# Mamba decay factors from a DRAM broadcast with per-partition ScalarE scales, plus regrouped score matmuls and PSUM banks

A Trainium2 kernel in Tile, reviewed for correctness before it was run.

## The reference

~~~python
import numpy as np
import jax
import jax.numpy as jnp
def _softmax(x, axis=-1):
    return jax.nn.softmax(x, axis=axis)
def _gelu(x):
    return jax.nn.gelu(x, approximate=True)
def _silu(x):
    return jax.nn.silu(x)
def _sigmoid(x):
    return jax.nn.sigmoid(x)
def _layernorm(x, axis=-1, eps=1e-05):
    m = jnp.mean(x, axis=axis, keepdims=True)
    v = jnp.var(x, axis=axis, keepdims=True)
    return (x - m) / jnp.sqrt(v + eps)
def _scatter_add(tgt, idx, src, axis=0):
    return tgt.at[idx].add(src)
def _segment_sum(src, seg, n):
    return jax.ops.segment_sum(src, seg, n)
kernel_name = 'mk_hybrid_d1_jaxref_r4_f501b4'
def setup_inputs(seed: int=0):
    np.random.seed(seed)
    _w = jnp.asarray
    def _L0_attn_a_setup():
        import jax, jax.numpy as jnp
        import numpy as np
        D_MODEL = 256
        D_STATE = 16
        DT_RANK = 64
        DT_MIN = 0.001
        DT_MAX = 0.1
        key = jax.random.key(seed)
        ks = jax.random.split(key, 7)
        B, S = (2, 512)
        return {'x': jax.random.normal(ks[0], (B, S, D_MODEL), jnp.float32), 'w_in': jax.random.normal(ks[1], (D_MODEL, D_MODEL), jnp.float32) / np.sqrt(D_MODEL).astype(np.float32), 'w_x': jax.random.normal(ks[2], (D_MODEL, DT_RANK + 2 * D_STATE), jnp.float32) / np.sqrt(D_MODEL).astype(np.float32), 'w_dt': jax.random.normal(ks[3], (DT_RANK, D_MODEL), jnp.float32) / np.sqrt(DT_RANK).astype(np.float32), 'b_dt': jnp.zeros((D_MODEL,), jnp.float32), 'A_log': jax.random.normal(ks[5], (D_MODEL, D_STATE), jnp.float32) * 0.5, 'Dp': jax.random.normal(ks[6], (D_MODEL,), jnp.float32)}
    _L0_attn_a_in = _L0_attn_a_setup()
    def _L0_attn_b_setup():
        import jax, jax.numpy as jnp
        import numpy as np
        from jax import lax
        N_EMBD = 256
        N_HEAD = 16
        HEAD_DIM = N_EMBD // N_HEAD
        EPS = 1e-06
        B, T = (4, 512)
        def _feature_map(x):
            return jax.nn.elu(x) + 1.0
        key = jax.random.key(seed)
        ks = jax.random.split(key, 5)
        scale = 1.0 / np.sqrt(N_EMBD)
        return {'x': jax.random.normal(ks[0], (B, T, N_EMBD), jnp.float32), 'W_attn': jax.random.normal(ks[1], (N_EMBD, 3 * N_EMBD), jnp.float32) * scale, 'b_attn': jax.random.normal(ks[2], (3 * N_EMBD,), jnp.float32) * 0.01, 'W_proj': jax.random.normal(ks[3], (N_EMBD, N_EMBD), jnp.float32) * scale, 'b_proj': jax.random.normal(ks[4], (N_EMBD,), jnp.float32) * 0.01}
    _L0_attn_b_in = _L0_attn_b_setup()
    def _L0_ffn_setup():
        import jax, jax.numpy as jnp
        import numpy as np
        BLOCK = 16
        _GRID = jnp.array([0.0, 0.5, 1.0, 1.5, 2.0, 3.0, 4.0, 6.0], dtype=jnp.float32)
        _MID = jnp.array([0.25, 0.75, 1.25, 1.75, 2.5, 3.5, 5.0], dtype=jnp.float32)
        def fp4_quant_dequant(x):
            shape = x.shape
            xb = x.reshape(shape[:-1] + (shape[-1] // BLOCK, BLOCK))
            scale = jnp.max(jnp.abs(xb), axis=-1, keepdims=True) / 6.0
            scale = jnp.maximum(scale, jnp.float32(1e-12))
            xn = xb / scale
            idx = jnp.searchsorted(_MID, jnp.abs(xn))
            q = _GRID[idx] * jnp.sign(xn) * scale
            return q.reshape(shape)
        def fp4_linear(x, w):
            xq = fp4_quant_dequant(x)
            wq = fp4_quant_dequant(w)
            return jnp.einsum('bsk,nk->bsn', xq, wq)
        key = jax.random.key(seed)
        k1, k2, k3, k4 = jax.random.split(key, 4)
        H, I = (256, 704)
        x = jax.random.normal(k1, (4, 1024, H), dtype=jnp.float32)
        w_gate = jax.random.normal(k2, (I, H), dtype=jnp.float32) * 0.02
        w_up = jax.random.normal(k3, (I, H), dtype=jnp.float32) * 0.02
        w_down = jax.random.normal(k4, (H, I), dtype=jnp.float32) * 0.02
        return {'x': x, 'w_gate': w_gate, 'w_up': w_up, 'w_down': w_down}
    _L0_ffn_in = _L0_ffn_setup()
    _d = {'L0_attn_a_x': _L0_attn_a_in['x'], 'L0_attn_a_w_in': _L0_attn_a_in['w_in'], 'L0_attn_a_w_x': _L0_attn_a_in['w_x'], 'L0_attn_a_w_dt': _L0_attn_a_in['w_dt'], 'L0_attn_a_b_dt': _L0_attn_a_in['b_dt'], 'L0_attn_a_A_log': _L0_attn_a_in['A_log'], 'L0_attn_a_Dp': _L0_attn_a_in['Dp'], 'L0_attn_b_W_attn': _L0_attn_b_in['W_attn'], 'L0_attn_b_b_attn': _L0_attn_b_in['b_attn'], 'L0_attn_b_W_proj': _L0_attn_b_in['W_proj'], 'L0_attn_b_b_proj': _L0_attn_b_in['b_proj'], 'L0_ffn_w_gate': _L0_ffn_in['w_gate'], 'L0_ffn_w_up': _L0_ffn_in['w_up'], 'L0_ffn_w_down': _L0_ffn_in['w_down']}
    _x0 = _d['L0_attn_a_x']
    _d['L0_attn_a_x'] = jax.random.normal(jax.random.fold_in(jax.random.key(seed), 1), (16, 512, 256), dtype=_x0.dtype)
    del _x0
    return _d
def reference(L0_attn_a_x, L0_attn_a_w_in, L0_attn_a_w_x, L0_attn_a_w_dt, L0_attn_a_b_dt, L0_attn_a_A_log, L0_attn_a_Dp, L0_attn_b_W_attn, L0_attn_b_b_attn, L0_attn_b_W_proj, L0_attn_b_b_proj, L0_ffn_w_gate, L0_ffn_w_up, L0_ffn_w_down):
    def _L0_attn_a_ref(x, w_in, w_x, w_dt, b_dt, A_log, Dp):
        import jax, jax.numpy as jnp
        import numpy as np
        D_MODEL = 256
        D_STATE = 16
        DT_RANK = 64
        DT_MIN = 0.001
        DT_MAX = 0.1
        x_in = jnp.einsum('bsd,de->bse', x, w_in)
        proj = jnp.einsum('bsd,dp->bsp', x_in, w_x)
        dt_low, Bm, Cm = jnp.split(proj, [DT_RANK, DT_RANK + D_STATE], axis=-1)
        dt = jax.nn.softplus(jnp.einsum('bsr,rd->bsd', dt_low, w_dt) + b_dt) * (DT_MAX - DT_MIN) + DT_MIN
        A = -jnp.exp(A_log)
        b, s, d = x.shape
        h0 = jnp.zeros((b, d, D_STATE), x.dtype)
        dt_tm = jnp.swapaxes(dt, 0, 1)
        u_tm = jnp.swapaxes(x_in, 0, 1)
        B_tm = jnp.swapaxes(Bm, 0, 1)
        C_tm = jnp.swapaxes(Cm, 0, 1)
        def step(h, inp):
            dtt, ut, bt, ct = inp
            dA = dtt[:, :, None] * A
            barA = jnp.exp(dA)
            inp_term = jnp.einsum('bdn,bn,bd->bn', dA, bt, ut)
            h = barA * h + inp_term[:, None, :]
            y = jnp.einsum('bdn,bn->bd', h, ct) + Dp * ut
            return (h, y)
        _, ys = jax.lax.scan(step, h0, (dt_tm, u_tm, B_tm, C_tm))
        return jnp.swapaxes(ys, 0, 1)
    def _L0_attn_b_ref(x, W_attn, b_attn, W_proj, b_proj):
        import jax, jax.numpy as jnp
        import numpy as np
        from jax import lax
        N_EMBD = 256
        N_HEAD = 16
        HEAD_DIM = N_EMBD // N_HEAD
        EPS = 1e-06
        B, T = (4, 512)
        def _feature_map(x):
            return jax.nn.elu(x) + 1.0
        Bb, Tt, C = x.shape
        qkv = x @ W_attn + b_attn
        q, k, v = jnp.split(qkv, 3, axis=-1)
        def to_heads(t):
            return t.reshape(Bb, Tt, N_HEAD, HEAD_DIM).transpose(1, 0, 2, 3)
        q = _feature_map(to_heads(q))
        k = _feature_map(to_heads(k))
        v = to_heads(v)
        def step(carry, inp):
            kv, ksum = carry
            qt, kt, vt = inp
            kv = kv + kt[..., :, None] * vt[..., None, :]
            ksum = ksum + kt
            num = jnp.einsum('bhi,bhij->bhj', qt, kv)
            den = jnp.einsum('bhi,bhi->bh', qt, ksum)[..., None] + EPS
            return ((kv, ksum), num / den)
        init = (jnp.zeros((Bb, N_HEAD, HEAD_DIM, HEAD_DIM), x.dtype), jnp.zeros((Bb, N_HEAD, HEAD_DIM), x.dtype))
        _, y = lax.scan(step, init, (q, k, v))
        y = y.transpose(1, 0, 2, 3).reshape(Bb, Tt, C)
        return y @ W_proj + b_proj
    def _L0_ffn_ref(x, w_gate, w_up, w_down):
        import jax, jax.numpy as jnp
        import numpy as np
        BLOCK = 16
        _GRID = jnp.array([0.0, 0.5, 1.0, 1.5, 2.0, 3.0, 4.0, 6.0], dtype=jnp.float32)
        _MID = jnp.array([0.25, 0.75, 1.25, 1.75, 2.5, 3.5, 5.0], dtype=jnp.float32)
        def fp4_quant_dequant(x):
            shape = x.shape
            xb = x.reshape(shape[:-1] + (shape[-1] // BLOCK, BLOCK))
            scale = jnp.max(jnp.abs(xb), axis=-1, keepdims=True) / 6.0
            scale = jnp.maximum(scale, jnp.float32(1e-12))
            xn = xb / scale
            idx = jnp.searchsorted(_MID, jnp.abs(xn))
            q = _GRID[idx] * jnp.sign(xn) * scale
            return q.reshape(shape)
        def fp4_linear(x, w):
            xq = fp4_quant_dequant(x)
            wq = fp4_quant_dequant(w)
            return jnp.einsum('bsk,nk->bsn', xq, wq)
        gate = fp4_linear(x, w_gate)
        y = fp4_linear(x, w_up)
        h = jax.nn.silu(gate) * y
        return fp4_linear(h, w_down)
    x = L0_attn_a_x
    x = x + _L0_attn_a_ref(_layernorm(x, axis=-1), L0_attn_a_w_in, L0_attn_a_w_x, L0_attn_a_w_dt, L0_attn_a_b_dt, L0_attn_a_A_log, L0_attn_a_Dp)
    x = x + _L0_ffn_ref(_layernorm(x, axis=-1), L0_ffn_w_gate, L0_ffn_w_up, L0_ffn_w_down)
    x = x + _L0_attn_b_ref(_layernorm(x, axis=-1), L0_attn_b_W_attn, L0_attn_b_b_attn, L0_attn_b_W_proj, L0_attn_b_b_proj)
    x = x + _L0_ffn_ref(_layernorm(x, axis=-1), L0_ffn_w_gate, L0_ffn_w_up, L0_ffn_w_down)
    return x
_drawn_inputs = setup_inputs
def setup_inputs(seed=0):
    import zlib
    import numpy as np
    out = dict(_drawn_inputs(seed))
    spreads = {'L0_attn_a_b_dt': (0.0, 0.1)}
    factors = {'L0_attn_b_W_attn': 8.0,
     'L0_attn_b_b_attn': 8.0,
     'L0_attn_b_W_proj': 8.0,
     'L0_attn_b_b_proj': 8.0,
     'L0_ffn_w_gate': 8.0,
     'L0_ffn_w_up': 8.0,
     'L0_ffn_w_down': 8.0}
    for name, (base, spread) in spreads.items():
        noise = np.random.default_rng([zlib.crc32(name.encode()), seed]).standard_normal(out[name].shape)
        drawn = base * np.exp(spread * noise) if base else spread * noise
        out[name] = jnp.asarray(drawn.astype(out[name].dtype))
    for name, factor in factors.items():
        out[name] = (out[name] * factor).astype(out[name].dtype)
    return out
~~~

## The kernel before

This version passed the check below.

~~~python
import math
from contextlib import ExitStack
import concourse.bass as bass
import concourse.tile as tile
from concourse import mybir
from concourse.bass import ts
from concourse.masks import make_identity
from concourse._compat import with_exitstack
F32 = mybir.dt.float32
BF16 = mybir.dt.bfloat16
AF = mybir.ActivationFunctionType
ALU = mybir.AluOpType
AX = mybir.AxisListType
PSUM = bass.MemoryType.PSUM
P = 128
BLK = 16
STEP = 4194304.0
FLOOR = 8389632.0
TWELFTH = 0.08333334
@with_exitstack
def kernel_body(
    ctx: ExitStack,
    tc: tile.TileContext,
    x: bass.AP,
    w_in: bass.AP,
    w_x: bass.AP,
    w_dt: bass.AP,
    b_dt: bass.AP,
    a_log: bass.AP,
    d_skip: bass.AP,
    w_attn: bass.AP,
    b_attn: bass.AP,
    w_proj: bass.AP,
    b_proj: bass.AP,
    w_gate: bass.AP,
    w_up: bass.AP,
    w_down: bass.AP,
    out: bass.AP,
):
    nc = tc.nc
    B, S, D = x.shape
    NS = a_log.shape[1]
    R = w_dt.shape[0]
    FF = w_gate.shape[0]
    NH = 16
    HD = D // NH
    NC = S // P
    ND = D // P
    NR = (FF + P - 1) // P
    HF = FF // 2
    HB = P // HD
    G8 = P // NS
    NBAR = 2
    NV = 3
    DT_MIN, DT_MAX = 0.001, 0.1
    LN_EPS, DEN_EPS = 1e-5, 1e-6
    const = ctx.enter_context(tc.tile_pool(name="const", bufs=1))
    ps = ctx.enter_context(tc.tile_pool(name="ps", bufs=5, space=PSUM))
    ps_y = ctx.enter_context(tc.tile_pool(name="ps_y", bufs=1, space=PSUM))
    ps_a = ctx.enter_context(tc.tile_pool(name="ps_a", bufs=1, space=PSUM))
    state = {"bar": 0, "v": 0}
    def bank(name):
        return ps.tile([P, 512], F32, tag="bank", name=name)
    ident = const.tile([P, P], F32, name="ident")
    make_identity(nc, ident)
    ones = const.tile([P, P], F32, name="ones")
    nc.gpsimd.memset(ones, 1.0)
    neg_half = const.tile([P, NC], F32, name="neg_half")
    nc.gpsimd.memset(neg_half, -0.5)
    LN_C = math.exp(-DT_MIN / (DT_MAX - DT_MIN))
    half_c = const.tile([P, 1], F32, name="half_c")
    nc.gpsimd.memset(half_c, 0.5 * LN_C)
    causal = const.tile([P, P], F32, name="causal")
    nc.gpsimd.affine_select(
        out=causal, in_=ones, compare_op=ALU.is_ge, fill=0.0, base=0,
        pattern=[[1, P]], channel_multiplier=-1,
    )
    blocks = const.tile([P, HB, HD], F32, name="blocks")
    nc.gpsimd.memset(blocks, 1.0)
    nc.gpsimd.affine_select(
        out=blocks, in_=blocks, compare_op=ALU.is_ge, fill=0.0, base=0,
        pattern=[[-HD, HB], [0, HD]], channel_multiplier=1,
    )
    nc.gpsimd.affine_select(
        out=blocks, in_=blocks, compare_op=ALU.is_ge, fill=0.0, base=HD - 1,
        pattern=[[HD, HB], [0, HD]], channel_multiplier=-1,
    )
    fold32 = const.tile([P, 32], F32, name="fold32")
    nc.vector.tensor_reduce(
        fold32, ident.rearrange("p (q c) -> p c q", c=32), AX.X, ALU.add
    )
    fold8 = const.tile([P, G8], F32, name="fold8")
    nc.vector.tensor_reduce(
        fold8, ident.rearrange("p (q c) -> p c q", c=G8), AX.X, ALU.add
    )
    red = const.tile([P, 4, 32], F32, name="red")
    nc.gpsimd.memset(red, 0.0)
    for j in range(4):
        nc.vector.tensor_copy(red[:, j, j * G8 : (j + 1) * G8], fold8)
    w_in_sb = const.tile([P, ND, D], F32, name="w_in_sb")
    nc.sync.dma_start(w_in_sb, w_in.rearrange("(k p) e -> p k e", p=P))
    w_x_v = w_x.rearrange("(k p) e -> p k e", p=P)
    w_lo_sb = const.tile([P, ND, P], F32, name="w_lo_sb")
    nc.sync.dma_start(w_lo_sb[:, :, 0:R], w_x_v[:, :, 0:R])
    nc.sync.dma_start(w_lo_sb[:, :, R : 2 * R], w_x_v[:, :, 0:R])
    w_bc_sb = const.tile([P, ND, 2 * NS], F32, name="w_bc_sb")
    nc.sync.dma_start(w_bc_sb, w_x_v[:, :, R : R + 2 * NS])
    w_b_sb = const.tile([P, ND, NS, G8], F32, name="w_b_sb")
    w_c_sb = const.tile([P, ND, NS, G8], F32, name="w_c_sb")
    for k in range(ND):
        nc.gpsimd.tensor_copy(
            w_b_sb[:, k], w_bc_sb[:, k, 0:NS].unsqueeze(2).to_broadcast([P, NS, G8])
        )
        nc.gpsimd.tensor_copy(
            w_c_sb[:, k], w_bc_sb[:, k, NS : 2 * NS].unsqueeze(2).to_broadcast([P, NS, G8])
        )
    w_dt_sb = const.tile([P, P], F32, name="w_dt_sb")
    for e in range(ND):
        nc.sync.dma_start(w_dt_sb[e * R : (e + 1) * R], w_dt[:, ts(e, P)])
    b_dt_sb = const.tile([P, ND], F32, name="b_dt_sb")
    d_sb = const.tile([P, ND], F32, name="d_sb")
    b_qk_sb = const.tile([P, 2 * ND], F32, name="b_qk_sb")
    with nc.allow_non_contiguous_dma(reason="a few small vectors, once"):
        nc.scalar.dma_start(b_dt_sb, b_dt.rearrange("(k p) -> p k", p=P))
        nc.scalar.dma_start(d_sb, d_skip.rearrange("(k p) -> p k", p=P))
        nc.scalar.dma_start(b_qk_sb, b_attn[0 : 2 * D].rearrange("(k p) -> p k", p=P))
    b_row = const.tile([1, 2, D], F32, name="b_row")
    nc.scalar.dma_start(b_row[:, 0], b_attn[2 * D : 3 * D].unsqueeze(0))
    nc.scalar.dma_start(b_row[:, 1], b_proj.unsqueeze(0))
    vpads = [const.tile([P, NH // 2, 4, HD], F32, name=f"vpad{i}") for i in range(NV)]
    for t in vpads:
        nc.gpsimd.memset(t, 0.0)
    a_sb = const.tile([P, ND, NS], F32, name="a_sb")
    nc.sync.dma_start(a_sb, a_log.rearrange("(k p) n -> p k n", p=P))
    base = const.tile([P, ND, NS], F32, name="base")
    nc.gpsimd.memset(base, math.e)
    nc.gpsimd.tensor_tensor(a_sb, base, a_sb, ALU.pow)
    nc.vector.tensor_scalar(a_sb, a_sb, -1.0, None, ALU.mult)
    a_rep = const.tile([P, ND, NS, G8], F32, name="a_rep")
    for k in range(ND):
        nc.gpsimd.tensor_copy(
            a_rep[:, k], a_sb[:, k].unsqueeze(2).to_broadcast([P, NS, G8])
        )
    spread = const.tile([P, ND, 4, NS, G8], F32, name="spread")
    for e in range(ND):
        for j in range(4):
            nc.gpsimd.tensor_tensor(
                spread[:, e, j],
                a_sb[:, e].unsqueeze(2).to_broadcast([P, NS, G8]),
                fold32[:, j * G8 : (j + 1) * G8].unsqueeze(1).to_broadcast([P, NS, G8]),
                ALU.mult,
            )
    d_diag = const.tile([P, ND, P], F32, name="d_diag")
    b_relu = const.tile([P, ND], F32, name="b_relu")
    for e in range(ND):
        nc.vector.tensor_scalar(d_diag[:, e], ident, d_sb[:, e : e + 1], None, ALU.mult)
    nc.vector.tensor_scalar(b_relu, b_dt_sb, DT_MAX - DT_MIN, None, ALU.mult)
    bars = [const.tile([P, 2, S], F32, name=f"bar{i}") for i in range(NBAR)]
    for t in bars:
        nc.gpsimd.memset(t[:, :, 0:1], 0.0)
    w_qkv_sb = const.tile([P, ND, 3 * D], F32, name="w_qkv_sb")
    nc.scalar.dma_start(w_qkv_sb, w_attn.rearrange("(k p) e -> p k e", p=P))
    w_o_sb = const.tile([P, ND, D], F32, name="w_o_sb")
    nc.scalar.dma_start(w_o_sb, w_proj.rearrange("(k p) e -> p k e", p=P))
    def fp4(pool, src, n, name):
        nb = n // BLK
        amax = pool.tile([P, nb], F32, tag="q_amax", name=f"amax_{name}")
        nc.vector.tensor_reduce(
            amax, src.rearrange("p (b k) -> p b k", k=BLK), AX.X, ALU.max,
            apply_absolute_value=True,
        )
        half = pool.tile([P, nb], F32, tag="q_half", name=f"half_{name}")
        nc.vector.tensor_scalar(half, amax, -TWELFTH, -0.5e-12, ALU.mult, ALU.min)
        inv = pool.tile([P, nb], F32, tag="q_inv", name=f"inv_{name}")
        nc.vector.reciprocal(inv, half)
        def blk(t):
            return t.rearrange("p (b k) -> p b k", k=BLK)
        v = pool.tile([P, n], F32, tag="q_v", name=f"v_{name}")
        nc.vector.tensor_tensor(
            blk(v), blk(src), inv.unsqueeze(2).to_broadcast([P, nb, BLK]), ALU.mult
        )
        big = pool.tile([P, n], BF16, tag="q_big", name=f"big_{name}")
        nc.scalar.activation(big, v, AF.Abs, scale=STEP)
        nc.vector.scalar_tensor_tensor(v, big, FLOOR, v, ALU.max, ALU.subtract)
        nc.vector.scalar_tensor_tensor(v, big, FLOOR, v, ALU.max, ALU.subtract)
        nc.vector.tensor_tensor(
            blk(src), blk(v), half.unsqueeze(2).to_broadcast([P, nb, BLK]), ALU.mult
        )
    wgT = const.tile([P, ND, FF], F32, name="wgT")
    wuT = const.tile([P, ND, FF], F32, name="wuT")
    wdT = const.tile([P, NR, D], F32, name="wdT")
    NF = FF // P
    TAIL = FF - NF * P
    with tc.tile_pool(name="prep", bufs=2) as prep:
        for w, wT, nm in ((w_gate, wgT, "g"), (w_up, wuT, "u")):
            raw = prep.tile([P, NR, D], F32, tag="raw", name=f"raw_{nm}")
            nc.sync.dma_start(
                raw[:, 0:NF, :], w[0 : NF * P, :].rearrange("(r p) d -> p r d", p=P)
            )
            if TAIL:
                nc.gpsimd.memset(raw[:, NF, :], 0.0)
                nc.sync.dma_start(raw[0:TAIL, NF, :], w[NF * P :, :])
            fp4(prep, raw.rearrange("p r d -> p (r d)"), NR * D, f"w{nm}")
            for k in range(ND):
                for r0 in range(0, NR, 4):
                    r1 = min(r0 + 4, NR)
                    width = min(r1 * P, FF) - r0 * P
                    pt = bank(f"pt_{nm}_{k}_{r0}")
                    for r in range(r0, r1):
                        nc.tensor.transpose(
                            pt[:, ts(r - r0, P)], raw[:, r, ts(k, P)], ident
                        )
                    nc.scalar.copy(wT[:, k, r0 * P : r0 * P + width], pt[:, :width])
        raw_d = prep.tile([P, ND, FF], F32, tag="raw", name="raw_d")
        nc.sync.dma_start(raw_d, w_down.rearrange("(k p) f -> p k f", p=P))
        fp4(prep, raw_d.rearrange("p k f -> p (k f)"), ND * FF, "wd")
        for r in range(NR):
            rows = min(P, FF - r * P)
            pt = bank(f"pt_d_{r}")
            for k in range(ND):
                nc.tensor.transpose(
                    pt[:rows, ts(k, P)], raw_d[:, k, r * P : r * P + rows], ident
                )
            nc.scalar.copy(wdT[:rows, r, :], pt[:rows, :D])
    xp = ctx.enter_context(tc.tile_pool(name="xp", bufs=3))
    small = ctx.enter_context(tc.tile_pool(name="small", bufs=2))
    one = ctx.enter_context(tc.tile_pool(name="one", bufs=1))
    att = ctx.enter_context(tc.tile_pool(name="att", bufs=2))
    acts = [ctx.enter_context(tc.tile_pool(name=f"act{i}", bufs=1)) for i in range(2)]
    def layernorm(i, xt, name):
        stats = small.tile(
            [P, NC, nc.vector.BN_STATS_DIM], F32, tag=f"stats{i}", name=f"st_{name}"
        )
        mv = small.tile([P, NC, nc.vector.BN_AGGR_DIM], F32, tag=f"mv{i}", name=f"mv_{name}")
        for c in range(NC):
            nc.vector.bn_stats(stats[:, c, :], xt[:, c, :])
            nc.vector.bn_aggr(mv[:, c, :], stats[:, c, :])
        var = small.tile([P, NC], F32, tag=f"var{i}", name=f"var_{name}")
        nc.vector.tensor_scalar(var, mv[:, :, 1], LN_EPS, None, ALU.add)
        rstd = small.tile([P, NC], F32, tag=f"rstd{i}", name=f"rstd_{name}")
        nc.gpsimd.tensor_tensor(rstd, var, neg_half, ALU.pow)
        xn = acts[i].tile([P, NC, D], F32, tag="xn", name=f"xn_{name}")
        for c in range(NC):
            nc.vector.tensor_scalar(
                xn[:, c, :], xt[:, c, :], mv[:, c, 0:1], rstd[:, c : c + 1],
                ALU.subtract, ALU.mult,
            )
        return xn
    def to_features(i, t, name):
        tT = acts[i].tile([P, ND, S], F32, tag="tT", name=f"tT_{name}")
        for k in range(ND):
            pt = bank(f"pt_{name}_{k}")
            for c in range(NC):
                nc.tensor.transpose(pt[:, ts(c, P)], t[:, c, ts(k, P)], ident)
            nc.scalar.copy(tT[:, k, :], pt)
        return tT
    def mamba(b, xt):
        xn = layernorm(0, xt, f"m{b}")
        yield 4
        xnT = to_features(0, xn, f"m{b}")
        yield 1
        u = one.tile([P, ND, S], F32, tag="u", name=f"u_{b}")
        for e in range(ND):
            pu = bank(f"pu_{b}_{e}")
            for k in range(ND):
                nc.tensor.matmul(
                    pu, w_in_sb[:, k, ts(e, P)], xnT[:, k, :],
                    start=(k == 0), stop=(k == ND - 1),
                )
            nc.scalar.copy(u[:, e, :], pu)
        yield 1
        def from_u(w, name):
            p = bank(f"{name}_{b}")
            for k in range(ND):
                nc.tensor.matmul(
                    p, w[:, k], u[:, k, :], start=(k == 0), stop=(k == ND - 1)
                )
            return p
        low = one.tile([P, S], F32, tag="low", name=f"low_{b}")
        nc.scalar.copy(low, from_u(w_lo_sb, "plo"))
        soft = one.tile([P, ND, S], F32, tag="soft", name=f"soft_{b}")
        dt = one.tile([P, ND, S], F32, tag="dt", name=f"dt_{b}")
        pz = [bank(f"pz_{b}_{e}") for e in range(ND)]
        for e in range(ND):
            nc.tensor.matmul(
                pz[e], w_dt_sb[e * R : (e + 1) * R], low[e * R : (e + 1) * R],
                start=True, stop=True,
            )
        for e in range(ND):
            nc.scalar.activation(soft[:, e, :], pz[e], AF.Abs, bias=b_dt_sb[:, e : e + 1])
            nc.scalar.activation(
                dt[:, e, :], pz[e], AF.Relu, bias=b_relu[:, e : e + 1], scale=DT_MAX - DT_MIN
            )
        nc.scalar.activation(soft, soft, AF.Tanh, scale=0.5)
        nc.scalar.activation(soft, soft, AF.Ln, bias=half_c, scale=0.5 * LN_C)
        nc.vector.scalar_tensor_tensor(dt, soft, DT_MIN - DT_MAX, dt, ALU.mult, ALU.add)
        yield 2
        bm = one.tile([P, S], F32, tag="bm", name=f"bm_{b}")
        nc.scalar.copy(bm, from_u(w_b_sb.rearrange("p k n i -> p k (n i)"), "pbm"))
        cm = one.tile([P, S], F32, tag="cm", name=f"cm_{b}")
        nc.scalar.copy(cm, from_u(w_c_sb.rearrange("p k n i -> p k (n i)"), "pcm"))
        dtu = one.tile([P, ND, S], F32, tag="soft", name=f"dtu_{b}")
        nc.gpsimd.tensor_tensor(dtu, dt, u, ALU.mult)
        pg = bank(f"pg_{b}")
        for k in range(ND):
            nc.tensor.matmul(
                pg, a_rep[:, k].rearrange("p n i -> p (n i)"), dtu[:, k, :],
                start=(k == 0), stop=(k == ND - 1),
            )
        inp = one.tile([P, 2, S], F32, tag="inp", name=f"inp_{b}")
        nc.vector.tensor_tensor(
            inp, bm.unsqueeze(1).to_broadcast([P, 2, S]),
            pg.unsqueeze(1).to_broadcast([P, 2, S]), ALU.mult,
        )
        yield 2
        yT = one.tile([P, ND, S], F32, tag="soft", name=f"yT_{b}")
        def decay(e, j, q0):
            da = ps_a.tile([P, 2, S], F32, tag="da", name=f"da_{b}_{e}_{j}_{q0}")
            for i in range(2):
                rows = slice(32 * (q0 + i), 32 * (q0 + i) + 32)
                nc.tensor.matmul(
                    da[:, i, :], spread[rows, e, j].rearrange("p n i -> p (n i)"),
                    dt[rows, e, :], start=True, stop=True,
                )
            bar = bars[state["bar"] % NBAR]
            state["bar"] += 1
            nc.scalar.activation(bar[:, :, 1:S], da[:, :, 1:S], AF.Exp, scale=0.5)
            nc.scalar.activation(bar[:, :, 1:S], bar[:, :, 1:S], AF.Square)
            return bar
        steps = [(e, j, q0) for e in range(ND) for j in range(4) for q0 in (0, 2)]
        ahead = decay(*steps[0])
        for at, (e, j, q0) in enumerate(steps):
            bar = ahead
            if at + 1 < len(steps):
                ahead = decay(*steps[at + 1])
            if j == 0 and q0 == 0:
                py = ps_y.tile([P, S], F32, tag="y", name=f"py_{b}_{e}")
                nc.tensor.matmul(py, d_diag[:, e], u[:, e, :], start=True, stop=False)
            h = one.tile([P, 2, S], F32, tag="hs", name=f"h_{b}_{e}_{j}_{q0}", bufs=2)
            nc.vector.tensor_tensor_scan(
                h.rearrange("p i t -> p (i t)"), bar.rearrange("p i t -> p (i t)"),
                inp.rearrange("p i t -> p (i t)"), 0.0, ALU.mult, ALU.add,
            )
            nc.vector.tensor_tensor(h, h, cm.unsqueeze(1).to_broadcast([P, 2, S]), ALU.mult)
            for i in range(2):
                rows = slice(32 * (q0 + i), 32 * (q0 + i) + 32)
                nc.tensor.matmul(
                    py[rows, :], red[:, j, :], h[:, i, :], start=False, stop=(j == 3)
                )
            if j == 3 and q0 == 2:
                nc.scalar.copy(yT[:, e, :], py)
            yield 3.5
        for c in range(0, NC, 2):
            pt = bank(f"pt_y_{b}_{c}")
            for i in range(2):
                for e in range(ND):
                    nc.tensor.transpose(
                        pt[:, ts(i * ND + e, P)], yT[:, e, ts(c + i, P)], ident
                    )
            nc.vector.tensor_tensor(
                xt[:, c : c + 2, :], xt[:, c : c + 2, :],
                pt.rearrange("p (c d) -> p c d", d=D), ALU.add,
            )
        yield 1.5
    def ffn(i, nm, xt):
        act = acts[i]
        xq = layernorm(i, xt, nm)
        yield 4
        fp4(act, xq.rearrange("p c d -> p (c d)"), NC * D, nm)
        yield 7
        xqT = to_features(i, xq, nm)
        yield 1
        def hidden(c):
            h = act.tile([P, FF], F32, tag="h", name=f"h_{nm}_{c}", bufs=2)
            for f in range(2):
                cols = ts(f, HF)
                pg = bank(f"pg_{nm}_{c}_{f}")
                pu = bank(f"pu_{nm}_{c}_{f}")
                for pw, wT in ((pg, wgT), (pu, wuT)):
                    for k in range(ND):
                        nc.tensor.matmul(
                            pw[:, :HF], xqT[:, k, ts(c, P)], wT[:, k, cols],
                            start=(k == 0), stop=(k == ND - 1),
                        )
                sg = act.tile([P, HF], F32, tag="sg", name=f"sg_{nm}_{c}_{f}", bufs=2)
                nc.scalar.activation(sg, pg[:, :HF], AF.Tanh, scale=0.5)
                nc.vector.scalar_tensor_tensor(
                    sg, sg, 1.0, pg[:, :HF], ALU.add, ALU.mult
                )
                nc.vector.scalar_tensor_tensor(
                    h[:, cols], sg, 0.5, pu[:, :HF], ALU.mult, ALU.mult
                )
                yield 1
            fp4(act, h, FF, f"{nm}_{c}")
            hs.append(h)
            yield 5
        def down(c, h):
            hqT = act.tile([P, NR, P], F32, tag="hqT", name=f"hqT_{nm}_{c}", bufs=2)
            for r0 in range(0, NR, 4):
                r1 = min(r0 + 4, NR)
                pt = bank(f"pt_h_{nm}_{c}_{r0}")
                for r in range(r0, r1):
                    rows = min(P, FF - r * P)
                    nc.tensor.transpose(
                        pt[:rows, ts(r - r0, P)], h[:, r * P : r * P + rows], ident
                    )
                full = min(r1, NF)
                nc.scalar.copy(
                    hqT[:, r0:full, :],
                    pt[:, : (full - r0) * P].rearrange("p (r t) -> p r t", t=P),
                )
                if r1 > NF:
                    nc.scalar.copy(hqT[:TAIL, NF, :], pt[:TAIL, ts(NF - r0, P)])
            po = bank(f"po_{nm}_{c}")
            for r in range(NR):
                rows = min(P, FF - r * P)
                nc.tensor.matmul(
                    po[:, :D], hqT[:rows, r, :], wdT[:rows, r, :],
                    start=(r == 0), stop=(r == NR - 1),
                )
            nc.vector.tensor_tensor(xt[:, c, :], xt[:, c, :], po[:, :D], ALU.add)
        hs = []
        yield from hidden(0)
        for c in range(NC):
            if c + 1 < NC:
                yield from hidden(c + 1)
            down(c, hs[c])
            yield 0.5
    def place(h):
        return h % 4, 2 * (h % HB // 4) + h // HB
    def attention(b, xt):
        xn = layernorm(1, xt, f"a{b}")
        yield 4
        xnT = to_features(1, xn, f"a{b}")
        yield 1
        qk = []
        for side in range(2):
            ft = att.tile([P, ND, S], F32, tag=f"qk{side}", name=f"qk_{b}_{side}", bufs=1)
            for e in range(ND):
                je = side * ND + e
                pz = bank(f"pqk_{b}_{je}")
                for k in range(ND):
                    nc.tensor.matmul(
                        pz, w_qkv_sb[:, k, ts(je, P)], xnT[:, k, :],
                        start=(k == 0), stop=(k == ND - 1),
                    )
                bias = b_qk_sb[:, je : je + 1]
                ep = att.tile([P, ND, S], F32, tag="ep", name=f"ep_{b}_{je}", bufs=1)
                nc.scalar.activation(ep[:, 0, :], pz, AF.Exp, bias=bias)
                nc.scalar.activation(ep[:, 1, :], pz, AF.Relu, bias=bias)
                nc.vector.scalar_tensor_tensor(
                    ft[:, e, :], ep[:, 0, :], 1.0, ep[:, 1, :], ALU.min, ALU.add
                )
                yield 0.7
            qk.append(ft)
        qf, kf = qk
        heads = []
        for side, ft in enumerate(qk):
            hd = att.tile([P, NH // 4, S], F32, tag=f"hd{side}", name=f"hd_{b}_{side}", bufs=1)
            for g in range(4):
                for half in range(2):
                    f0 = (g + 4 * half) * HD
                    nc.sync.dma_start(
                        hd[32 * g : 32 * g + HD, 2 * half : 2 * half + 2, :],
                        ft[f0 : f0 + HD, :, :],
                    )
            heads.append(hd)
        qh, kh = heads
        yield 1
        run = att.tile([P, ND, S], F32, tag="ep", name=f"run_{b}", bufs=1)
        for e in range(ND):
            nc.vector.tensor_tensor_scan(
                run[:, e, :], kf[:, e, :], kf[:, e, :], 0.0, ALU.add, ALU.max
            )
        nc.gpsimd.tensor_tensor(run, run, qf, ALU.mult)
        pden = bank(f"pden_{b}")
        for c in range(NC):
            for e in range(ND):
                nc.tensor.matmul(
                    pden[:, c * NH + e * HB : c * NH + (e + 1) * HB],
                    run[:, e, ts(c, P)], blocks[:, :, 0], start=True, stop=True,
                )
        den = small.tile([P, NC * NH], F32, tag="den", name=f"den_{b}")
        nc.vector.tensor_scalar(den, pden[:, : NC * NH], DEN_EPS, None, ALU.add)
        nc.vector.reciprocal(den, den)
        yield 4
        def scores(c):
            tok = ts(c, P)
            pv = bank(f"pv_{b}_{c}")
            for k in range(ND):
                nc.tensor.matmul(
                    pv[:, :D], xnT[:, k, tok], w_qkv_sb[:, k, 2 * D : 3 * D],
                    start=(k == 0), stop=False,
                )
            nc.tensor.matmul(pv[:, :D], ones[0:1, :], b_row[:, 0], start=False, stop=True)
            vp = vpads[state["v"] % NV]
            state["v"] += 1
            nc.scalar.copy(
                vp[:, :, 0:4:3, :], pv[:, :D].rearrange("p (a b i) -> p a b i", b=2, i=HD)
            )
            sm = [None] * 4
            for pair in ((0, 1), (2, 3)):
                psc = {g: bank(f"psc_{b}_{c}_{g}") for g in pair}
                for s in range(NH // 4):
                    for g in pair:
                        rows = slice(32 * g, 32 * g + HD)
                        nc.tensor.matmul(
                            psc[g][:, ts(s, P)], kh[rows, s, tok], qh[rows, s, tok],
                            start=True, stop=True,
                        )
                for g in pair:
                    sm[g] = att.tile(
                        [P, NH // 4, P], F32, tag="sm", name=f"sm_{b}_{c}_{g}", bufs=6
                    )
                    nc.vector.tensor_tensor(
                        sm[g], psc[g].rearrange("p (s t) -> p s t", t=P),
                        causal.unsqueeze(1).to_broadcast([P, NH // 4, P]), ALU.mult,
                    )
                yield 1.4
            ready.append((vp, sm))
        kv = [None]
        def attend(c, vp, sm):
            tok = ts(c, P)
            pn = bank(f"pn_{b}_{c}")[:, : ND * P].rearrange("p (e t) -> p e t", t=P)
            for e in range(ND):
                if c > 0:
                    nc.tensor.matmul(
                        pn[:, e, :], kv[0][:, e, :], qf[:, e, tok], start=(e == 0), stop=False
                    )
                for odd in range(2):
                    for q in range(4):
                        h = e * HB + 2 * q + odd
                        g, slot = place(h)
                        nc.tensor.matmul(
                            pn[32 * q : 32 * q + 32, e, :],
                            vp[:, h // 2, 2 * odd : 2 * odd + 2, :], sm[g][:, slot, :],
                            start=(c == 0 and e == 0 and odd == 0),
                            stop=(e == ND - 1 and odd == 1),
                        )
            num = att.tile([P, ND, P], F32, tag="num", name=f"num_{b}_{c}")
            nc.scalar.copy(num, pn)
            dx = att.tile([P, ND * HB, HD], F32, tag="dx", name=f"dx_{b}_{c}")
            nc.gpsimd.tensor_copy(
                dx, den[:, c * NH : (c + 1) * NH].unsqueeze(2).to_broadcast([P, NH, HD])
            )
            pr = bank(f"pr_{b}_{c}")[:, : ND * P].rearrange("p (e t) -> p e t", t=P)
            for e in range(ND):
                nc.tensor.transpose(
                    pr[:, e, :], dx[:, e * HB : (e + 1) * HB, :].rearrange("p h i -> p (h i)"),
                    ident,
                )
            yT = att.tile([P, ND, P], F32, tag="yTc", name=f"yT_{b}_{c}")
            nc.vector.tensor_tensor(yT, num, pr, ALU.mult)
            if c < NC - 1:
                pk = bank(f"pk_{b}_{c}")
                for e in range(ND):
                    nc.tensor.transpose(pk[:, ts(e, P)], kf[:, e, tok], ident)
                kt = att.tile([P, D], F32, tag="kt", name=f"kt_{b}_{c}")
                nc.scalar.copy(kt, pk[:, :D])
                pkv = bank(f"pkv_{b}_{c}")[:, :D].rearrange("p (e t) -> p e t", t=P)
                if c > 0:
                    nc.tensor.matmul(pkv, ident, kv[0], start=True, stop=False)
                for e in range(ND):
                    nc.tensor.matmul(
                        pkv[:, e, :], kt[:, ts(e, P)], vp[:, 4 * e : 4 * e + 4, 0:4:3, :],
                        start=(c == 0 and e == 0), stop=(e == ND - 1),
                    )
                kv[0] = att.tile([P, ND, P], F32, tag="kv", name=f"kv_{b}_{c}")
                nc.vector.tensor_tensor(
                    kv[0], pkv,
                    blocks.rearrange("p h i -> p (h i)").unsqueeze(1).to_broadcast([P, ND, P]),
                    ALU.mult,
                )
            return yT
        def project(c, yT):
            po = bank(f"pro_{b}_{c}")
            for e in range(ND):
                nc.tensor.matmul(
                    po[:, :D], yT[:, e, :], w_o_sb[:, e, :], start=(e == 0), stop=False
                )
            nc.tensor.matmul(po[:, :D], ones[0:1, :], b_row[:, 1], start=False, stop=True)
            nc.vector.tensor_tensor(xt[:, c, :], xt[:, c, :], po[:, :D], ALU.add)
        ready = []
        yield from scores(0)
        for c in range(NC):
            if c + 1 < NC:
                yield from scores(c + 1)
            yT = attend(c, *ready[c])
            yield 1
            project(c, yT)
            yield 0.5
    def load(b):
        xt = xp.tile([P, NC, D], F32, tag="x", name=f"x_{b}")
        nc.sync.dma_start(xt, x[b].rearrange("(c p) d -> p c d", p=P))
        return xt
    def first(b, xt):
        yield from mamba(b, xt)
        yield from ffn(0, f"f{b}", xt)
    def second(b, xt):
        yield from attention(b, xt)
        yield from ffn(1, f"g{b}", xt)
        nc.sync.dma_start(out[b].rearrange("(c p) d -> p c d", p=P), xt)
    FIRST, SECOND = 111.0, 73.0
    def by_turns(halves):
        done = [0.0] * len(halves)
        alive = list(range(len(halves)))
        while alive:
            i = min(alive, key=lambda i: done[i] / halves[i][1])
            try:
                done[i] += next(halves[i][0])
            except StopIteration:
                alive.remove(i)
    xs = [load(0)]
    by_turns([(first(0, xs[0]), FIRST)])
    for b in range(B):
        halves = [(second(b, xs[b]), SECOND)]
        if b + 1 < B:
            xs.append(load(b + 1))
            halves.append((first(b + 1, xs[b + 1]), FIRST))
        by_turns(halves)
_INS = [
    'L0_attn_a_x', 'L0_attn_a_w_in', 'L0_attn_a_w_x', 'L0_attn_a_w_dt', 'L0_attn_a_b_dt',
    'L0_attn_a_A_log', 'L0_attn_a_Dp', 'L0_attn_b_W_attn', 'L0_attn_b_b_attn',
    'L0_attn_b_W_proj', 'L0_attn_b_b_proj', 'L0_ffn_w_gate', 'L0_ffn_w_up', 'L0_ffn_w_down',
]
def kernel(**inputs):
    import numpy as _np
    import concourse.bacc as _bacc
    import concourse.tile as _tile
    from concourse import mybir as _mybir
    from concourse.bass_utils import run_bass_kernel_spmd as _run
    nc = _bacc.Bacc("TRN2", target_bir_lowering=False, num_devices=1)
    arrays, args = {}, []
    for name in _INS:
        a = _np.ascontiguousarray(inputs[name])
        arrays[f"in_{name}_dram"] = a
        args.append(nc.dram_tensor(f"in_{name}_dram", a.shape, _mybir.dt.from_np(a.dtype), kind="ExternalInput").ap())
    shape = arrays["in_L0_attn_a_x_dram"].shape
    args.append(nc.dram_tensor("out_0_dram", shape, _mybir.dt.float32, kind="ExternalOutput").ap())
    with _tile.TileContext(nc) as tc:
        kernel_body(tc, *args)
    r = _run(nc, [arrays], core_ids=[0])
    return r.results[0]["out_0_dram"]
~~~

## The change

The change takes the spreading of `dt` over state and feature partitions off TensorE. `dt` is stored once per batch in a DRAM tile, and broadcast DMAs bring each group of eight features back replicated over the sixteen states. ScalarE then applies A through the per-partition `scale=a_col[:, g : g + 1]` of the Exp. The two PSUM banks this frees go to the shared pool, so attention can run its score matmuls over all four row groups at once; the change also runs the y matmuls over all four column groups together.

~~~diff
--- before.py
+++ after.py
@@ -50,15 +50,19 @@
     HF = FF // 2
     HB = P // HD
     G8 = P // NS
     NBAR = 2
+    NSP = 3
     NV = 3
+    NSM = 6
     DT_MIN, DT_MAX = 0.001, 0.1
     LN_EPS, DEN_EPS = 1e-5, 1e-6
     const = ctx.enter_context(tc.tile_pool(name="const", bufs=1))
-    ps = ctx.enter_context(tc.tile_pool(name="ps", bufs=5, space=PSUM))
+    ps = ctx.enter_context(tc.tile_pool(name="ps", bufs=7, space=PSUM))
     ps_y = ctx.enter_context(tc.tile_pool(name="ps_y", bufs=1, space=PSUM))
-    ps_a = ctx.enter_context(tc.tile_pool(name="ps_a", bufs=1, space=PSUM))
+    dram = ctx.enter_context(
+        tc.tile_pool(name="dram", bufs=2, space=bass.MemoryType.DRAM)
+    )
     state = {"bar": 0, "v": 0}
     def bank(name):
         return ps.tile([P, 512], F32, tag="bank", name=name)
     ident = const.tile([P, P], F32, name="ident")
@@ -84,12 +88,8 @@
     nc.gpsimd.affine_select(
         out=blocks, in_=blocks, compare_op=ALU.is_ge, fill=0.0, base=HD - 1,
         pattern=[[HD, HB], [0, HD]], channel_multiplier=-1,
     )
-    fold32 = const.tile([P, 32], F32, name="fold32")
-    nc.vector.tensor_reduce(
-        fold32, ident.rearrange("p (q c) -> p c q", c=32), AX.X, ALU.add
-    )
     fold8 = const.tile([P, G8], F32, name="fold8")
     nc.vector.tensor_reduce(
         fold8, ident.rearrange("p (q c) -> p c q", c=G8), AX.X, ALU.add
     )
@@ -140,17 +140,19 @@
     for k in range(ND):
         nc.gpsimd.tensor_copy(
             a_rep[:, k], a_sb[:, k].unsqueeze(2).to_broadcast([P, NS, G8])
         )
-    spread = const.tile([P, ND, 4, NS, G8], F32, name="spread")
-    for e in range(ND):
-        for j in range(4):
-            nc.gpsimd.tensor_tensor(
-                spread[:, e, j],
-                a_sb[:, e].unsqueeze(2).to_broadcast([P, NS, G8]),
-                fold32[:, j * G8 : (j + 1) * G8].unsqueeze(1).to_broadcast([P, NS, G8]),
-                ALU.mult,
-            )
+    NG = D // G8
+    a_col = const.tile([P, NG], F32, name="a_col")
+    with nc.allow_non_contiguous_dma(reason="A by states and features, once"):
+        for n in range(NS):
+            nc.sync.dma_start(
+                a_col[n * G8 : (n + 1) * G8], a_log[:, n].rearrange("(g i) -> i g", i=G8)
+            )
+    base_col = const.tile([P, NG], F32, name="base_col")
+    nc.gpsimd.memset(base_col, math.e)
+    nc.gpsimd.tensor_tensor(a_col, base_col, a_col, ALU.pow)
+    nc.vector.tensor_scalar(a_col, a_col, -0.5, None, ALU.mult)
     d_diag = const.tile([P, ND, P], F32, name="d_diag")
     b_relu = const.tile([P, ND], F32, name="b_relu")
     for e in range(ND):
         nc.vector.tensor_scalar(d_diag[:, e], ident, d_sb[:, e : e + 1], None, ALU.mult)
@@ -293,8 +295,10 @@
             )
         nc.scalar.activation(soft, soft, AF.Tanh, scale=0.5)
         nc.scalar.activation(soft, soft, AF.Ln, bias=half_c, scale=0.5 * LN_C)
         nc.vector.scalar_tensor_tensor(dt, soft, DT_MIN - DT_MAX, dt, ALU.mult, ALU.add)
+        dd = dram.tile([D, S], F32, tag="dt", name=f"dd_{b}")
+        nc.sync.dma_start(dd.rearrange("(e p) t -> p e t", p=P), dt)
         yield 2
         bm = one.tile([P, S], F32, tag="bm", name=f"bm_{b}")
         nc.scalar.copy(bm, from_u(w_b_sb.rearrange("p k n i -> p k (n i)"), "pbm"))
         cm = one.tile([P, S], F32, tag="cm", name=f"cm_{b}")
@@ -313,41 +317,52 @@
             pg.unsqueeze(1).to_broadcast([P, 2, S]), ALU.mult,
         )
         yield 2
         yT = one.tile([P, ND, S], F32, tag="soft", name=f"yT_{b}")
-        def decay(e, j, q0):
-            da = ps_a.tile([P, 2, S], F32, tag="da", name=f"da_{b}_{e}_{j}_{q0}")
-            for i in range(2):
-                rows = slice(32 * (q0 + i), 32 * (q0 + i) + 32)
-                nc.tensor.matmul(
-                    da[:, i, :], spread[rows, e, j].rearrange("p n i -> p (n i)"),
-                    dt[rows, e, :], start=True, stop=True,
-                )
+        def spread(e, j, q0):
+            sp = one.tile([P, 2, S], F32, tag="sp", name=f"sp_{b}_{e}_{j}_{q0}", bufs=NSP)
+            src = dd.rearrange("(e q j i) t -> e j i q t", q=4, j=4, i=G8)[e, j, :, q0 : q0 + 2]
+            nc.sync.dma_start(
+                sp.rearrange("(n i) q t -> n i q t", i=G8),
+                src.unsqueeze(0).to_broadcast([NS, G8, 2, S]),
+            )
+            return sp
+        def decay(sp, e, j, q0):
             bar = bars[state["bar"] % NBAR]
             state["bar"] += 1
-            nc.scalar.activation(bar[:, :, 1:S], da[:, :, 1:S], AF.Exp, scale=0.5)
+            for i in range(2):
+                g = 16 * e + 4 * (q0 + i) + j
+                nc.scalar.activation(
+                    bar[:, i, 1:S], sp[:, i, 1:S], AF.Exp, scale=a_col[:, g : g + 1]
+                )
             nc.scalar.activation(bar[:, :, 1:S], bar[:, :, 1:S], AF.Square)
             return bar
         steps = [(e, j, q0) for e in range(ND) for j in range(4) for q0 in (0, 2)]
-        ahead = decay(*steps[0])
+        sps = [spread(*steps[at]) for at in range(NSP - 1)]
+        ahead = decay(sps[0], *steps[0])
         for at, (e, j, q0) in enumerate(steps):
             bar = ahead
+            if at + NSP - 1 < len(steps):
+                sps.append(spread(*steps[at + NSP - 1]))
             if at + 1 < len(steps):
-                ahead = decay(*steps[at + 1])
+                ahead = decay(sps[at + 1], *steps[at + 1])
             if j == 0 and q0 == 0:
                 py = ps_y.tile([P, S], F32, tag="y", name=f"py_{b}_{e}")
                 nc.tensor.matmul(py, d_diag[:, e], u[:, e, :], start=True, stop=False)
-            h = one.tile([P, 2, S], F32, tag="hs", name=f"h_{b}_{e}_{j}_{q0}", bufs=2)
+            h = one.tile([P, 2, S], F32, tag="hs", name=f"h_{b}_{e}_{j}_{q0}", bufs=3)
             nc.vector.tensor_tensor_scan(
                 h.rearrange("p i t -> p (i t)"), bar.rearrange("p i t -> p (i t)"),
                 inp.rearrange("p i t -> p (i t)"), 0.0, ALU.mult, ALU.add,
             )
             nc.vector.tensor_tensor(h, h, cm.unsqueeze(1).to_broadcast([P, 2, S]), ALU.mult)
-            for i in range(2):
-                rows = slice(32 * (q0 + i), 32 * (q0 + i) + 32)
-                nc.tensor.matmul(
-                    py[rows, :], red[:, j, :], h[:, i, :], start=False, stop=(j == 3)
-                )
+            if q0 == 0:
+                h0 = h
+            else:
+                for q in range(4):
+                    nc.tensor.matmul(
+                        py[32 * q : 32 * q + 32, :], red[:, j, :], (h0, h)[q // 2][:, q % 2, :],
+                        start=False, stop=(j == 3),
+                    )
             if j == 3 and q0 == 2:
                 nc.scalar.copy(yT[:, e, :], py)
             yield 3.5
         for c in range(0, NC, 2):
@@ -497,27 +512,26 @@
             state["v"] += 1
             nc.scalar.copy(
                 vp[:, :, 0:4:3, :], pv[:, :D].rearrange("p (a b i) -> p a b i", b=2, i=HD)
             )
-            sm = [None] * 4
-            for pair in ((0, 1), (2, 3)):
-                psc = {g: bank(f"psc_{b}_{c}_{g}") for g in pair}
-                for s in range(NH // 4):
-                    for g in pair:
-                        rows = slice(32 * g, 32 * g + HD)
-                        nc.tensor.matmul(
-                            psc[g][:, ts(s, P)], kh[rows, s, tok], qh[rows, s, tok],
-                            start=True, stop=True,
-                        )
-                for g in pair:
-                    sm[g] = att.tile(
-                        [P, NH // 4, P], F32, tag="sm", name=f"sm_{b}_{c}_{g}", bufs=6
-                    )
-                    nc.vector.tensor_tensor(
-                        sm[g], psc[g].rearrange("p (s t) -> p s t", t=P),
-                        causal.unsqueeze(1).to_broadcast([P, NH // 4, P]), ALU.mult,
-                    )
-                yield 1.4
+            yield 0.1
+            psc = [bank(f"psc_{b}_{c}_{g}") for g in range(4)]
+            for s in range(NH // 4):
+                for g in range(4):
+                    rows = slice(32 * g, 32 * g + HD)
+                    nc.tensor.matmul(
+                        psc[g][:, ts(s, P)], kh[rows, s, tok], qh[rows, s, tok],
+                        start=True, stop=True,
+                    )
+            sm = []
+            for g in range(4):
+                t = att.tile([P, NH // 4, P], F32, tag="sm", name=f"sm_{b}_{c}_{g}", bufs=NSM)
+                nc.vector.tensor_tensor(
+                    t, psc[g].rearrange("p (s t) -> p s t", t=P),
+                    causal.unsqueeze(1).to_broadcast([P, NH // 4, P]), ALU.mult,
+                )
+                sm.append(t)
+            yield 2.8
             ready.append((vp, sm))
         kv = [None]
         def attend(c, vp, sm):
             tok = ts(c, P)
~~~

## The check

The check is the build for the chip, then a run in the instruction-level simulator with its race detector on. The run must end, and the outputs must be finite and agree with the reference within bounds. The ways it can end:

A. it passes
B. a data race: two accesses to the same memory (SBUF, PSUM or DRAM) that nothing orders, a PSUM bank conflict among them
C. a semaphore race: a wait that different increments can meet, or an increment or clear that is not ordered with a wait and can change what the wait sees
D. deadlock or hang: instructions wait on each other for ever, whether the build finds the cycle, the simulator stops, or the run times out
E. NaN or inf turns up in an output or on the way
F. wrong values: finite, but they differ from the reference by more than the check allows
G. a read of memory that was never written or still holds another tile's data, or an access out of bounds
H. the build refuses the kernel: no space, an operand or instruction that the hardware rules do not allow, or a check of the builder such as low-precision accumulation
I. the chip stops the program with an error

## The review, before the run

**SBUF space (least trusted).** All pools except `prep` stay open together, so their bytes per partition add up.

- `const`: about 53,216. The large items are `bars` 8,192, `vpads` 6,144, `w_qkv_sb` 6,144, `wgT` and `wuT` 11,264, and `wdT` 6,144.
- `xp`: 3 × 4,096 = 12,288. `small`: about 1,280.
- `one`: `u`, `soft`, `dt` and `inp` take 16,384, and `low`, `bm` and `cm` take 6,144. `hs` takes 3 × 4,096 = 12,288 and `sp` takes 3 × 4,096 = 12,288. The total is 47,104.
- `att`: `qk0`, `qk1` and `ep` take 12,288, `hd0` and `hd1` 16,384, `sm` 6 × 2,048 = 12,288, and five double-buffered 1,024-byte tags 10,240. The total is 51,200.
- `acts`: each has `xn` 4,096, `tT` 4,096, `h` 5,632, `sg` 2,816, `hqT` 6,144, `q_v` 4,096, `q_big` 2,048 and small tiles 768. That is 29,696 each and 59,392 for both.

The sum is about 224,480 bytes, or 219.2 KiB. The Trainium skill's page "SBUF — State Buffer" gives 224 KiB active on trn2 and about 208 KiB (212,992 bytes) usable after the DMA-descriptor scratch.

The same count for the earlier version gives about 212,064 bytes, which fits with under 1 KiB to spare. Its reuse of the tags "soft" and "ep" fits a full memory. The change frees `spread` (4,096) and `fold32` (128). It adds `sp` (12,288), one more `hs` buffer (4,096) and two 128-byte columns, a net gain of about 12 KiB. `ps_a` was PSUM, so removing it returns no SBUF.

**The broadcast DMA.** `sp.rearrange("(n i) q t -> n i q t", i=G8)` puts partition steps in two dims. The skill's DMA page warns that on the SBUF side only dim 0 selects partitions unless a DGE shape register walks the destination. If the destination is not merged to 128 partitions, it could be refused or mis-addressed. The source keeps four dims (16 at step zero, 8, 2, 512), which is a second place the builder could object.

**PSUM.** `ps` at 7 banks plus `ps_y` at 1 makes 8, which fits. `psc` holds four banks, and all are read before the next yield, so the ring advances. Each row group writes its own bank.

**py accumulation.** The `d_diag` matmul with `start=True` covers all 128 partitions. The four quadrant matmuls then accumulate with `start=False`, as before.

**sp ring.** At trip `at`, step `at + 2` is loaded. The slot it takes belonged to step `at - 1`, whose Exp reads were emitted earlier. Three slots suffice.

**h ring.** `h0` and `h` stay live until the q0 = 2 matmuls. Three slots hold the pair and the next one.

**DRAM tile.** `dd` is written by one DMA and read by sixteen. It is a pool tile, so Tile tracks the dependency.

**Indices.** Feature = 128e + 32q + 8j + i, so the column is 16e + 4q + j. This matches `g = 16 * e + 4 * (q0 + i) + j`. `a_col` partition n·8 + i matches the broadcast order.

**Numerics.** `a_col` holds −0.5·exp(a_log). Exp followed by Square gives exp(dt·A), as before. Column 0 of each `bar` remains zero, which resets the scan.

**Deadlock and semaphores.** Every wait comes from Tile, and trace order is itself a valid schedule for slots and banks.

The numerics and ordering close. The space count does not, and it stops the build before any instruction runs.

Chances: A 0.14, B 0.02, C 0.01, D 0.02, E 0.01, F 0.03, G 0.02, H 0.74, I 0.01

Forecast: H

## The result

The version was refused by the build.

~~~text
ValueError: Not enough space for pool "act1" with 29 kb per partition, max_allocated=0 in MemoryType.SB. There was 17.625 kb per partition left
  Pool allocated at kernel.py:231
  line 655, in kernel: kernel_body(tc, *args)
~~~

## The repair

A later version passed the same check. Against the failing version:

~~~diff
--- before.py
+++ after.py
@@ -52,8 +52,8 @@
     G8 = P // NS
     NBAR = 2
     NSP = 3
-    NV = 3
-    NSM = 6
+    NV = 2
+    NSM = 5
     DT_MIN, DT_MAX = 0.001, 0.1
     LN_EPS, DEN_EPS = 1e-5, 1e-6
     const = ctx.enter_context(tc.tile_pool(name="const", bufs=1))
@@ -278,7 +278,7 @@
                     p, w[:, k], u[:, k, :], start=(k == 0), stop=(k == ND - 1)
                 )
             return p
-        low = one.tile([P, S], F32, tag="low", name=f"low_{b}")
+        low = one.tile([P, S], F32, tag="bm", name=f"low_{b}")
         nc.scalar.copy(low, from_u(w_lo_sb, "plo"))
         soft = one.tile([P, ND, S], F32, tag="soft", name=f"soft_{b}")
         dt = one.tile([P, ND, S], F32, tag="dt", name=f"dt_{b}")
@@ -296,8 +296,12 @@
         nc.scalar.activation(soft, soft, AF.Tanh, scale=0.5)
         nc.scalar.activation(soft, soft, AF.Ln, bias=half_c, scale=0.5 * LN_C)
         nc.vector.scalar_tensor_tensor(dt, soft, DT_MIN - DT_MAX, dt, ALU.mult, ALU.add)
-        dd = dram.tile([D, S], F32, tag="dt", name=f"dd_{b}")
-        nc.sync.dma_start(dd.rearrange("(e p) t -> p e t", p=P), dt)
+        dd = dram.tile([ND, 2, 32, 2, S], F32, tag="dt", name=f"dd_{b}")
+        for e in range(ND):
+            for q in range(4):
+                nc.sync.dma_start(
+                    dd[e, q // 2, :, q % 2, :], dt[32 * q : 32 * q + 32, e, :]
+                )
         yield 2
         bm = one.tile([P, S], F32, tag="bm", name=f"bm_{b}")
         nc.scalar.copy(bm, from_u(w_b_sb.rearrange("p k n i -> p k (n i)"), "pbm"))
@@ -311,7 +315,7 @@
                 pg, a_rep[:, k].rearrange("p n i -> p (n i)"), dtu[:, k, :],
                 start=(k == 0), stop=(k == ND - 1),
             )
-        inp = one.tile([P, 2, S], F32, tag="inp", name=f"inp_{b}")
+        inp = one.tile([P, 2, S], F32, tag="dt", name=f"inp_{b}")
         nc.vector.tensor_tensor(
             inp, bm.unsqueeze(1).to_broadcast([P, 2, S]),
             pg.unsqueeze(1).to_broadcast([P, 2, S]), ALU.mult,
@@ -320,10 +324,10 @@
         yT = one.tile([P, ND, S], F32, tag="soft", name=f"yT_{b}")
         def spread(e, j, q0):
             sp = one.tile([P, 2, S], F32, tag="sp", name=f"sp_{b}_{e}_{j}_{q0}", bufs=NSP)
-            src = dd.rearrange("(e q j i) t -> e j i q t", q=4, j=4, i=G8)[e, j, :, q0 : q0 + 2]
+            src = dd[e, q0 // 2, j * G8 : (j + 1) * G8].rearrange("i q t -> i (q t)")
             nc.sync.dma_start(
-                sp.rearrange("(n i) q t -> n i q t", i=G8),
-                src.unsqueeze(0).to_broadcast([NS, G8, 2, S]),
+                sp.rearrange("p q t -> p (q t)"),
+                src.unsqueeze(0).to_broadcast([NS, G8, 2 * S]),
             )
             return sp
         def decay(sp, e, j, q0):
@@ -551,9 +555,9 @@
                             start=(c == 0 and e == 0 and odd == 0),
                             stop=(e == ND - 1 and odd == 1),
                         )
-            num = att.tile([P, ND, P], F32, tag="num", name=f"num_{b}_{c}")
+            num = att.tile([P, ND, P], F32, tag="num", name=f"num_{b}_{c}", bufs=1)
             nc.scalar.copy(num, pn)
-            dx = att.tile([P, ND * HB, HD], F32, tag="dx", name=f"dx_{b}_{c}")
+            dx = att.tile([P, ND * HB, HD], F32, tag="dx", name=f"dx_{b}_{c}", bufs=1)
             nc.gpsimd.tensor_copy(
                 dx, den[:, c * NH : (c + 1) * NH].unsqueeze(2).to_broadcast([P, NH, HD])
             )
@@ -563,13 +567,13 @@
                     pr[:, e, :], dx[:, e * HB : (e + 1) * HB, :].rearrange("p h i -> p (h i)"),
                     ident,
                 )
-            yT = att.tile([P, ND, P], F32, tag="yTc", name=f"yT_{b}_{c}")
+            yT = att.tile([P, ND, P], F32, tag="yTc", name=f"yT_{b}_{c}", bufs=1)
             nc.vector.tensor_tensor(yT, num, pr, ALU.mult)
             if c < NC - 1:
                 pk = bank(f"pk_{b}_{c}")
                 for e in range(ND):
                     nc.tensor.transpose(pk[:, ts(e, P)], kf[:, e, tok], ident)
-                kt = att.tile([P, D], F32, tag="kt", name=f"kt_{b}_{c}")
+                kt = att.tile([P, D], F32, tag="kt", name=f"kt_{b}_{c}", bufs=1)
                 nc.scalar.copy(kt, pk[:, :D])
                 pkv = bank(f"pkv_{b}_{c}")[:, :D].rearrange("p (e t) -> p e t", t=P)
                 if c > 0:
~~~

## Which parts matter

Each of these was run through the same check:

- the repair without its part at lines 281 to 281 (from `low = one.tile([P, S], F32, tag="low", name=f"low_{b}")`) of the failing version: passed the check
- the repair without its part at lines 554 to 556 (from `num = att.tile([P, ND, P], F32, tag="num", name=f"num_{b}_{c}")`) of the failing version: passed the check
- the repair without its part at lines 566 to 572 (from `yT = att.tile([P, ND, P], F32, tag="yTc", name=f"yT_{b}_{c}")`) of the failing version: passed the check
- only the part of the repair at lines 299 to 314 (from `dd = dram.tile([D, S], F32, tag="dt", name=f"dd_{b}")`) of the failing version: was refused by the build ("ValueError: Input dims and shape must have the same length. input_dims = [["e", "q", "j", "i"], ["t"]], input_shape = [2, 2, 32, 2, 512] /   line 628, in by_turns: done[i] += next(halves[i][0]) /   line 615, in first: yield from mamba(b, xt)")
- only the part of the repair at lines 323 to 326 (from `src = dd.rearrange("(e q j i) t -> e j i q t", q=4, j=4, i=G8)[e, j, :`) of the failing version: was refused by the build ("IndexError: too many indices for AP: access pattern is 2-dimensional, but 3 were indexed /   line 624, in by_turns: done[i] += next(halves[i][0]) /   line 611, in first: yield from mamba(b, xt)")
- the repair without its part at lines 299 to 314 (from `dd = dram.tile([D, S], F32, tag="dt", name=f"dd_{b}")`) of the failing version: was refused by the build ("IndexError: too many indices for AP: access pattern is 2-dimensional, but 3 were indexed /   line 624, in by_turns: done[i] += next(halves[i][0]) /   line 611, in first: yield from mamba(b, xt)")

## Why

**The fault.** The change asks for more SBUF per partition than the allocator has. Two lines are responsible: `sp = one.tile([P, 2, S], F32, tag="sp", ..., bufs=NSP)` with `NSP = 3` adds 3 × 4,096 = 12,288 bytes, and the `hs` tag going from `bufs=2` to `bufs=3` adds 4,096. `a_col` and `base_col` add 256. Removing `spread` and `fold32` gives back 4,224. The net growth is 12,416 bytes. Dropping `ps_a` frees PSUM banks only.

**The message.** The pools that stay open with `act1` sum as follows:

- `const` 53,216
- `xp` 12,288
- `small` 1,280
- `one` 47,104
- `att` 51,200
- `act0` 29,696

That is 194,784 bytes. `act1` needs 29,696 bytes, exactly the 29 kb in the message. The 17.625 kb left is 18,048 bytes, so the shortfall is 11,648 bytes (11.375 KiB). The sum implies a limit of 212,832 bytes, 160 below the 208 KiB that the Trainium skill's page "SBUF — State Buffer" calls usable. Those 160 bytes are unexplained. By the same count the earlier version had about 768 bytes free.

`act1` did not change. It is named because the pools opened before it leave less space than it needs. Its 29 kb includes tags used only in the second half's FFN, so the body had already been traced, and the traceback shows no `by_turns` frame.

**What the repair frees.**

| Line | Bytes |
|---|---|
| `NV = 2` | 2,048 |
| `NSM = 5` | 2,048 |
| `low` under tag `bm` | 2,048 |
| `inp` under tag `dt` | 4,096 |
| `num`, `dx` at `bufs=1` | 2,048 |
| `yTc`, `kt` at `bufs=1` | 2,048 |

The total is 14,336 bytes, leaving about 2,688 spare. This is a real cure, since the tiles now fit. Sharing `dt` became possible because the decay step no longer reads `dt` from SBUF. Its readers, the stores to `dd` and the `dtu` product, are all emitted before `inp`.

The runs agree with the margin. Omitting any one of three 2,048-byte parts (`low`; `num` with `dx`; `yTc` with `kt`) still passed, with about 640 bytes to spare. None of them is needed alone. By the arithmetic, omitting two of them, or only the `inp` sharing, would leave a shortage of about 1,408 bytes (not run).

**What is unrelated to space.** The new layout `dd = dram.tile([ND, 2, 32, 2, S], ...)`, its eight stores, and the new `src` and destination view in `spread` change no SBUF size. The refusals on the partial runs ("Input dims and shape must have the same length", "too many indices for AP") come from joining the old layout of `dd` to the new reader, or the reverse. They say nothing about the original fault. The part at lines 299 to 314 also carries the `inp` tag, so no run isolates that line.

**Not settled.** No run keeps the old `dd` layout and the old split destination `sp.rearrange("(n i) q t -> n i q t", i=G8)` with enough space freed. Tracing accepted them; whether later build stages and the simulator would is unknown. By the arithmetic, `NV = 2`, `NSM = 5`, `inp` on tag `dt`, and any two of the three 2,048-byte parts free enough space; they were not run without the `dd` changes.

## On a chip

The build produced no program, so nothing could run on a chip. The limit reflects real memory: by the skill's SBUF page trn2 has 224 KiB per partition with 16 KiB reserved for DMA descriptors, so the roughly 219 KiB asked for would run into that reserve; what harm that would do here is not shown, since the kernel issues its DMAs from `nc.sync` and `nc.scalar` only.

## The review in hindsight

The forecast of H was right, and for the right reason. The deciding step was summing every tag times its buffers over all pools open together, "about 224,480 bytes, or 219.2 KiB", against 212,992 usable, and repeating the count on the passing version. The tool's 29 kb for `act1` matches the review's 29,696 exactly. Its implied overrun of 11,488 bytes is 160 short of the tool's 11,648.

One closing argument was wrong: "trace order is itself a valid schedule for slots and banks". The code runs `yield from scores(c + 1)` before `attend(c, ...)`, so eight `sm` tiles are live in trace order while `NSM = 6`. The third `sm` write of the later chunk must wait for a reader that stands later in the code. The same flaw touches "all are read before the next yield, so the ring advances". The build has to move `attend` matmuls ahead. The repaired version passed with `NSM = 5`, so no deadlock followed, but that line did not close the suspicion.

The concern about the broadcast destination stays open: tracing accepted it, and the repair replaced it.

## What to carry to other kernels

When a change adds a ring of tiles or raises `bufs`, total every tag's bytes times its buffers over all pools open at once and compare with about 208 KiB per partition on trn2. Freed PSUM banks do not count toward that sum. The pool named in the refusal may only be the last one opened, so look for what grew elsewhere. When data moves out of SBUF, check whether its old tile's tag can be shared: with one buffer, every remaining reader of the old tile must be able to run before the first write of the new one, as with `inp` taking over `dt`.
